# A change to a kernel

A Trainium2 kernel in raw Bass. Each change is traced through the code before it is run; then its result is given, and at the end why.

## The inputs

From the reference program:

~~~python
kernel_name = 'mk_early_fusion_embed_d1_tok_img2048_r4_3ef0eb'
~~~

The reference program's inputs, by name, type and shape:

~~~text
x: float32 [4, 128, 64, 2]
x_txt: int32 [4, 512]
L0_tok_log_dt: float32 [128, 2]
L0_tok_Lambda: float32 [64, 2]
L0_txt_emb_table: float32 [50257, 128]
L0_txt_conv_w: float32 [128, 128, 3]
L0_txt_conv_b: float32 [128]
L0_txt_spos0: float32 [128, 128]
L0_txt_spos1: float32 [128, 128]
L0_attn_q_weight: float32 [512, 512]
L0_attn_k_weight: float32 [512, 512]
L0_attn_v_weight: float32 [512, 512]
L0_attn_o_weight: float32 [512, 512]
L0_attn_q_bias: float32 [512]
L0_attn_k_bias: float32 [512]
L0_attn_v_bias: float32 [512]
L0_attn_o_bias: float32 [512]
L0_ffn_gate_w: float32 [8, 512]
L0_ffn_gate_b: float32 [8]
L0_ffn_w1: float32 [8, 1024, 512]
L0_ffn_b1: float32 [8, 1024]
L0_ffn_w2: float32 [8, 512, 512]
L0_ffn_b2: float32 [8, 512]
~~~

## The kernel

This version passes the check below. Parts that the changes do not touch are left out, as marked.

~~~python
from contextlib import ExitStack
import numpy as np
import concourse.bass as bass
from concourse import mybir
P = 128
F32 = mybir.dt.float32
BF16 = mybir.dt.bfloat16
I32 = mybir.dt.int32
U32 = mybir.dt.uint32
ALU = mybir.AluOpType
ACT = mybir.ActivationFunctionType
AX = mybir.AxisListType
B, H_SSM, N_SSM, L = 4, 128, 64, 512
D_EMB = 128
COMPS = 5
T = COMPS * P
TOK = B * T
TILES = TOK // P
HEADS, HD = 32, 16
CHUNK = 64
NCH = TOK // CHUNK
IT = L // P
# ... lines 23 to 26 left out
STEPS_J, STEPS_I = 32, 16
TRIG = STEPS_J + 2 * STEPS_I
HALF_TURN = np.float32(0.4999998)
class Chain:
    def __init__(self, eng, sem):
        self.eng, self.sem, self.n = eng, sem, 0
    def __call__(self, ins):
        ins.then_inc(self.sem, 1)
        self.n += 1
        self.eng.wait_ge(self.sem, self.n)
def shape_constants():
    c = {}
    c["ident"] = np.eye(P, dtype=np.float32)
    depth = D_EMB // 2
    pos = np.arange(L, dtype=np.float32)[:, None]
    dep = (np.arange(depth, dtype=np.float32)[None, :] / np.float32(depth)).astype(np.float32)
    rates = (np.float32(1.0) / np.power(np.float32(10000.0), dep)).astype(np.float32)
    ang = (pos * rates).astype(np.float32)
    c["posenc"] = np.concatenate([np.sin(ang), np.cos(ang)], axis=-1).astype(np.float32)
    j = np.arange(STEPS_J, dtype=np.float32)
    i = STEPS_J * np.arange(STEPS_I, dtype=np.float32)
    tv = np.concatenate([j, i, i])
    sv = np.concatenate([np.full(STEPS_J, STEPS_J - 1.0), np.full(2 * STEPS_I, float(L - STEPS_J))])
    top = np.arange(P) < N_SSM
    turns = np.zeros((P, 3), np.float32)
    turns[top] = (0.25, 0.25, 0.5)
    turns[~top] = (0.0, 0.5, -0.25)
    c["ssm_steps"] = np.broadcast_to(np.stack([tv, sv]), (P, 2, TRIG)).astype(np.float32)
    quarter = np.broadcast_to(np.array([0.0, np.pi / 2, 0.0], np.float32), (P, 3))
    c["ssm_phase"] = np.stack([turns, turns * np.float32(2 * np.pi), turns + HALF_TURN, turns - HALF_TURN, quarter],
                              axis=1).astype(np.float32)
    half = (np.arange(NCH)[:, None] % 2 == (np.arange(P)[None, :] >= CHUNK)).astype(np.float32)
    own = (np.arange(NCH)[:, None] // 2 == np.arange(TILES)[None, :]).astype(np.float32)
    c["tilesel"] = (half[:, None, :] * own[:, :, None]).astype(np.float32)
    c["batchsel"] = np.ascontiguousarray(c["tilesel"][:T // CHUNK, :COMPS])
    c["expert_no"] = np.arange(EXP_N, dtype=np.float32) - EXP_N
    c["unit_no"], c["col_no"], c["col_spare"] = places()
    c["lane_no"] = np.arange(P, dtype=np.float32)
    c["tile_no"] = np.arange(TILES, dtype=np.float32) + 1
    c["tri"] = (np.arange(P)[:, None] < np.arange(P)[None, :]).astype(np.float32)
    return c
def early_fusion_kernel(nc, a, out):
    ctx = ExitStack()
    with ctx:
        def sb(name, shape, dt=F32, c=ctx):
            return c.enter_context(nc.sbuf_tensor(name, shape, dt))
        def dram(name, shape, dt=F32):
            return nc.dram_tensor(name, shape, dt, kind="Internal").ap()
        d_q = dram("d_q", (3, B * L, T), BF16)
        d_k = dram("d_k", (3, B * L, T), BF16)
        d_v = dram("d_v", (B * HEADS // 4, P, COMPS, 4 * 32))
# ... lines 78 to 88 left out
        identb = sb("identb", [P, P], BF16)
        ones = sb("ones", [P, P])
        hs = sb("hs", [P, TILES, L])
        wTq = [sb(f"wTq{n}", [P, IT, L], BF16) for n in range(4)]
        sw = sb("sw", [P, 4, IT])
        swrow = sb("swrow", [P, 2, L])
# ... lines 95 to 102 stand in the diff
        s_acc = ctx.enter_context(nc.semaphore("residual_out"))
        s_xg = [ctx.enter_context(nc.semaphore(f"rows_gathered{c}")) for c in range(RING)]
        xg = [wTq[c][:].rearrange("p i o -> p (i o)").bitcast(F32).rearrange("p (q x) -> p q x", q=UNIT // P) for c in range(RING)]
        def gather(pool, n):
            for q in range(tiles_in(n)):
                j = first_tile(n) + q
                pool.indirect_dma_start(xg[n % RING][:, q], None, d_x2, bass.IndirectOffsetOnAxis(slot_token[:, j:j + 1], 0)
                                        ).then_inc(s_xg[n % RING], 16)
        def load_expert(sp, n, w, free=lambda k: None):
            e = sp.value_load(unit_e[0:1, n:n + 1], min_val=0, max_val=EXP_N - 1)
            for k, at, end in ((0, 0, 2 * WPART), (1, 2 * WPART, 3 * WPART)):
# ... lines 114 to 120 stand in the diff
        s_sumin, s_rs, s_rout = (ctx.enter_context(nc.semaphore(n)) for n in ("sums_in", "sums_inverted", "inverses_out"))
        s_den = ctx.enter_context(nc.semaphore("context_divided"))
        s_centred = [ctx.enter_context(nc.semaphore(f"context_centred{b}")) for b in range(B)]
        spare = shared[:, 2 * IT * T:]
# ... lines 125 to 132 stand in the diff
        osb = [sb(f"osb{u}", [P, T], c=middle) for u in range(2)]
        s_ost = [ctx.enter_context(nc.semaphore(f"context_out{u}")) for u in range(2)]
        def load_o(sp):
            rows = a["o_wT"].rearrange("(i p) o -> p i o", p=P)
            for k in range(2):
                sp.dma_start(wTo[k], rows[:, k * IT // 2:(k + 1) * IT // 2]).then_inc(s_oin, 16)
            sp.dma_start(bias_o[:], a["L0_attn_o_bias"].partition_broadcast(EARLY * (T // CHUNK))).then_inc(s_oin, 16)
        def load_late_sums(sp):
            for k in range(T // LATE_COLS):
                sp.dma_start(late[k * HEADS:(k + 1) * HEADS], heads[EARLY * HEADS:, HD, k * LATE_COLS:(k + 1) * LATE_COLS]
# ... lines 143 to 147 left out
        def load_context(sp, b):
            for i in range(IT):
                at = (b * IT + i) * (HEADS // IT)
                sp.dma_start(xT4[:, b, i], heads[at:at + HEADS // IT, 0:HD]).then_inc(s_ctx[b], 16)
        def load_inverses(sp, b):
            for i in range(IT):
                at = (b * IT + i) * (HEADS // IT)
                sp.dma_start(den[:, b % 2, i], d_sum[at:at + HEADS // IT].unsqueeze(1).broadcast_to([HEADS // IT, HD, T])
                             ).then_inc(s_ctx[b], 16)
        attend(nc, a, locals())
# ... lines 158 to 163 stand in the diff
    ident, identb, ones, hs, wTq, sw, swrow = (g[n] for n in ("ident", "identb", "ones", "hs", "wTq", "sw", "swrow"))
    mv = g["mv"]
    ctx = ExitStack()
    with ctx:
        def sb(name, shape, dt=F32):
            return ctx.enter_context(nc.sbuf_tensor(name, shape, dt))
        def sem(name):
            return nc.alloc_semaphore(name=name)
# ... lines 172 to 202 left out
        def piece(at, n, *shape):
            v = scratch[:, at * H_SSM:(at + n) * H_SSM]
# ... lines 205 to 211 left out
        PARTS = 4
        CH = H_SSM // PARTS
        ring = sb("ring", [P, 2, 3, CH * TRIG])
        ps = [ctx.enter_context(nc.psum_tensor(f"p1_{i}", [P, 512], F32)) for i in range(8)]
# ... lines 216 to 220 left out
        s_smin, s_exp, s_share, s_sel = (sem(n) for n in ("softmax_maxima", "softmax_exps", "softmax_shares", "softmax_ready"))
# ... lines 222 to 237 left out
        def _(sp):
# ... lines 239 to 241 left out
            for half in range(2):
                rows = slice(half * N_SSM, (half + 1) * N_SSM)
                sp.dma_start(lam[rows, :], a["L0_tok_Lambda"]).then_inc(s_ssmin, 16)
                sp.dma_start(Wc[rows], a["xT"].rearrange("r n c h -> n r c h")).then_inc(s_ssmin, 16)
            sp.dma_start(steps[:], a["ssm_steps"]).then_inc(s_ssmin, 16)
            sp.dma_start(phase[:], a["ssm_phase"]).then_inc(s_ssmin, 16)
            for dst, src in ((ident[:], a["ident"]), (pe_t[:], a["posenc"].rearrange("(t p) d -> p t d", p=P)),
# ... lines 249 to 251 left out
                sp.dma_start(dst, src).then_inc(s_const, 16)
# ... lines 253 to 255 left out
        def _(pool):
            pool.wait_ge(s_ids, 16)
            for t in range(NT):
                pool.indirect_dma_start(emb[:, t], None, a["L0_txt_emb_table"],
                                        bass.IndirectOffsetOnAxis(ids[:, t:t + 1], 0)).then_inc(s_gath, 16)
        @block.scalar
        def _(act):
            chain = Chain(act, c_act)
            def ssm_sines(q):
                X0, X1, X2 = tables(q)
                act.wait_ge(s_ang, q + 1)
                for n, cols in enumerate(BLOCKS):
                    act.activation(X2[:, :, cols], X1[:, :, cols], ACT.Sin, scale=-float(2 * np.pi),
                                   bias=phase[:, 1, n:n + 1]).then_inc(s_sin, 1)
# ... lines 270 to 273 left out
            def ssm_copies(q):
                act.wait_ge(s_kmm, q + 1)
                for n, bank in enumerate(ssm_banks(q)):
                    h = q * CH + 16 * n
                    act.copy(kout[:, h:h + 16], bank[0:B * STEPS_I].rearrange("p (h j) -> p h j", h=16)).then_inc(s_kev, 1)
            def weight_ints(n):
                act.wait_ge(s_wamax, n + 1)
                for o in range(IT):
                    ins = act.activation(wnat[n][:, o], wnat[n][:, o], ACT.Identity, scale=wrs[:, n, o:o + 1],
                                         bias=magic[:, 0:1])
                chain(ins)
                act.activation(wi[n][:], wnat[n], ACT.Identity, bias=magic[:, 1:2]).then_inc(s_wint, 1)
# ... lines 286 to 290 left out
            def softmax_shares(k):
                act.wait_ge(s_share, k + 1)
                act.wait_ge(s_exp, NT * (k + 1))
                for t in range(NT):
                    act.activation(sel[:, t], sel[:, t], ACT.Copy, scale=share[:, k, t:t + 1]).then_inc(s_sel, 1)
# ... lines 296 to 307 left out
            def conv_rows(b):
                act.wait_ge(s_cv, b + 1)
                act.activation(hs[:, b * COMPS + 3], ps[b][:], ACT.Identity, bias=convb[:]).then_inc(s_conv, 1)
            def soft_rows(k, b):
                act.wait_ge(s_tp, (2 + 2 * k) * B + b + 1)
                act.copy(hs[:, b * COMPS + 2 * (k + 1)], ps[4 * k + b][:]).then_inc(s_ev, 1)
            def turned_shares(k, b):
                act.wait_ge(s_tp, (1 + 2 * k) * B + b + 1)
                act.copy(selT[:, b], ps[4 + b][:]).then_inc(s_ev, 1)
            for n in range(4):
                weight_ints(n)
            for n in range(2):
                act.wait_ge(s_swr, IT * (n + 1))
                act.copy(swrow[:, n], ps[6 + n][:]).then_inc(s_swe, 1)
            for n in range(4):
                for i in range(IT):
                    m = n * IT + i
                    act.wait_ge(s_wtp, m + 1)
                    act.copy(wTq[n][:, i], ps[m % 4][:].bitcast(BF16)[:, 0:L]).then_inc(s_wev, 1)
            softmax(0, lambda t: emb[:, t])
            for b in range(B):
                act.wait_ge(s_tp, b + 1)
                act.copy(xT[:, b, 2:], ps[b][:]).then_inc(s_ev, 1)
# ... lines 331 to 356 left out
        def _(pe):
# ... lines 358 to 401 left out
            for b in range(B):
                pe.wait_ge(s_sel, TT * (b + 1))
# ... lines 404 to 418 left out
            for b in range(B):
                pe.wait_ge(s_sel, NT + TT * (b + 1))
# ... lines 421 to 436 left out
        def _(dve):
# ... lines 438 to 548 left out
            for b in range(B):
                dve.scalar_tensor_tensor(emb[:, b * TT:(b + 1) * TT], emb[:, b * TT:(b + 1) * TT],
                                         float(np.sqrt(np.float32(D_EMB))), pe_t[:], ALU.mult, ALU.add).then_inc(s_x, 1)
# ... lines 552 to 587 left out
            rows = hs[:].rearrange("p (c k) l -> p c k l", k=COMPS)[:, :, 0].rearrange("p c (i j) -> p c i j", i=STEPS_I)
# ... lines 589 to 591 left out
class Quantizer:
    NB = T // CHUNK
    def __init__(self, nc, ctx, ident, ones, ps_t, ps_b, tag):
        def sb(name, shape, dt=F32):
            return ctx.enter_context(nc.sbuf_tensor(f"{name}{tag}", shape, dt))
# ... lines 597 to 605 left out
        self.bias_ready = ctx.enter_context(nc.semaphore(f"chunk_bias_ready{tag}"))
        self.centred = ctx.enter_context(nc.semaphore(f"centred{tag}"))
        self.cmax_ready = ctx.enter_context(nc.semaphore(f"chunk_max_ready{tag}"))
        self.cmax_turned = ctx.enter_context(nc.semaphore(f"chunk_max_turned{tag}"))
        self.tmax_ready = ctx.enter_context(nc.semaphore(f"tmax_ready{tag}"))
        self.tmax_spread = ctx.enter_context(nc.semaphore(f"tmax_spread{tag}"))
        self.tmb_copied = ctx.enter_context(nc.semaphore(f"tmax_copied{tag}"))
# ... lines 613 to 623 left out
    def vector(self, dve, chain, b, x, out, done):
# ... lines 625 to 664 left out
        dve.scalar_tensor_tensor(o3, x3, QMAX, wide(self.F[:]), ALU.min, ALU.mult).then_inc(done, 1)
class GroupQuantizer:
    NB = T // CHUNK
    def __init__(self, nc, ctx, ident, ones, ps_t, ps_b, tag, batches, room=None):
        def sb(name, shape, dt=F32):
            return ctx.enter_context(nc.sbuf_tensor(f"{name}{tag}", shape, dt))
        def sem(name):
            return ctx.enter_context(nc.semaphore(f"{name}{tag}"))
# ... lines 673 to 697 left out
    def centre(self, eng, b, x):
        return eng.tensor_tensor(self.chunks(x), self.chunks(x), self.spread(self.ncb[:, :, self.columns(b)]), ALU.add)
    def extremes(self, dve, chain, b, x):
        at = self.columns(b)
        chain(dve.tensor_reduce(self.mx[:, :, at], self.chunks(x), AX.X, ALU.max))
        chain(dve.tensor_reduce(self.mn[:, :, at], self.chunks(x), AX.X, ALU.min))
        chain(dve.tensor_tensor(self.ncb[:, :, at], self.mx[:, :, at], self.mn[:, :, at], ALU.add))
        dve.tensor_scalar(self.ncb[:, :, at], self.ncb[:, :, at], -0.5, None, ALU.mult).then_inc(self.bias_ready, 1)
    def scales(self, dve, chain, k, ready):
# ... lines 707 to 726 left out
        chain(dve.tensor_scalar(bits(self.tp[:]), bits(self.tp[:]), -1.0, float(2 * UNITY), ALU.mult, ALU.add))
# ... lines 728 to 737 left out
    def apply(self, dve, chain, b, x, out, done):
        x4 = self.chunks(x)
        chain(dve.tensor_tensor(x4, x4, self.spread(self.s[:, :, self.columns(b)]), ALU.mult))
        self.round(dve, chain, b, x, out, done)
    def round(self, dve, chain, b, x, out, done):
        at = self.columns(b)
# ... lines 744 to 747 left out
        for i in range(IT):
            ins = dve.scalar_tensor_tensor(o4[:, i], x4[:, i], QMAX, self.F[:, i, at].unsqueeze(2).broadcast_to(
                [P, self.NB, CHUNK]), ALU.min, ALU.mult)
        ins.then_inc(done, 1)
def project(nc, a, g):
    ident, identb, ones, hs, wTq, sw, swrow = (g[n] for n in ("ident", "identb", "ones", "hs", "wTq", "sw", "swrow"))
    d_q, d_k, d_v, mv = g["d_q"], g["d_k"], g["d_v"], g["mv"]
    NB = Quantizer.NB
    ctx = ExitStack()
    with ctx:
        def sb(name, shape, dt=F32):
            return ctx.enter_context(nc.sbuf_tensor(name, shape, dt))
        def sem(name):
            return ctx.enter_context(nc.semaphore(name))
# ... lines 762 to 775 stand in the diff
        D = 4
        flat = xT[:].rearrange("p b i t -> p (b i t)")
        y = flat[:, 0:D * T].rearrange("p (n t) -> p n t", n=D)
        r1 = flat[:, D * T:2 * D * T].rearrange("p (n t) -> p n t", n=D)
        vx = flat[:, 2 * D * T:2 * D * T + 2 * HEADS * 32].rearrange("p (n h c) -> p n h c", n=2, h=HEADS)
        parts = xn[:].rearrange("p n c l -> p (n c l)").bitcast(BF16)[:, 0:D * 3 * T].rearrange("p (n s t) -> p n s t", n=D, s=3)
        ps = ctx.enter_context(nc.psum_tensor("p2", [P, 8, 512], F32))
        turned = ps[0:3 * NCH, 4:6].bitcast(BF16)
# ... lines 784 to 789 left out
        s_bmm, s_bt, s_btt, s_bparts, s_pturn, s_biasT, s_sel = (sem(n) for n in (
# ... lines 791 to 795 left out
        s_qk = [sem(f"qk_out{n}") for n in range(D)]
        s_vmm, s_v, s_ones = sem("v_products"), sem("v_ready"), sem("v_ones")
        s_vout = [sem(f"v_out{n}") for n in range(2)]
        block = ctx.enter_context(nc.Block())
        BANKS = 4
        s_centred = [sem(f"centred_by_{n}") for n in ("gpsimd", "scalar")]
        s_scales, s_gtok = sem("chunk_scales_ready"), sem("token_scales_ready")
        s_steps = sem("chunk_steps_inverted")
        LAST = B - 1
# ... lines 805 to 810 stand in the diff
        def _(sp):
            for n, w in enumerate("qkv"):
                sp.dma_start(wTf[:, n], a[f"{w}_wT"].rearrange("(i p) o -> p i o", p=P)).then_inc(s_in, 16)
                sp.dma_start(bias[:, n], a[f"L0_attn_{w}_bias"].partition_broadcast(NCH)).then_inc(s_in, 16)
            for s in range(3):
                sp.dma_start(chunk_of[s * NCH:(s + 1) * NCH], a["tilesel"]).then_inc(s_in, 16)
            def store_qk(k):
                w, o, b = QK[k]
                sp.wait_ge(s_lo, k + 1)
                dst = (d_q, d_k)[w]
                sp.dma_start(dst[:, b * L + o * P:b * L + (o + 1) * P].rearrange("s p t -> p s t"),
                             parts[:, k % D]).then_inc(s_qk[k % D], 16)
# ... lines 823 to 828 stand in the diff
                    sp.dma_start(d_v[b * HEADS // 4:(b + 1) * HEADS // 4, :, c].rearrange("g p c -> p g c"),
                                 vx[:, r % 2].rearrange("p (g h) c -> p g (h c)", h=4)).then_inc(s_vout[r % 2], 16)
            store_qk(NQ - 2)
            store_qk(NQ - 1)
            for n in range(D):
                sp.wait_ge(s_qk[n], 16 * NQ // D)
            for n in range(2):
                sp.wait_ge(s_vout[n], 8 * TILES)
        @block.scalar
        def _(act):
            act.wait_ge(s_var, 1)
            act.activation(sd[:], mv[:, :, 1], ACT.Sqrt).then_inc(s_std, 1)
            for r in range(TILES):
                b, c = divmod(r, COMPS)
                act.wait_ge(s_turn, r + 1)
# ... lines 844 to 850 stand in the diff
                    x = xT[:, LAST, i, c * CHUNK:(c + 1) * CHUNK]
                    k = LAST * NB + c
                    ins = act.activation(x, x, ACT.Identity, bias=quant.ncb[:, i, k:k + 1])
            ins.then_inc(s_centred[1], 1)
            act.wait_ge(s_scales, 1)
            g = quant.gb[:].rearrange("p (t h) -> p t h", h=2)
            for half in range(2):
                rows = slice(half * CHUNK, (half + 1) * CHUNK)
                act.copy(gtok[rows], g[rows, :, half]).then_inc(s_gtok, 1)
# ... lines 860 to 868 left out
            for n in range(3):
                act.copy(biasT[:, n].rearrange("p i o -> p (i o)"),
                         turned[:, n // 2, n % 2 * L:(n % 2 + 1) * L]).then_inc(s_biasT, 1)
            def mid(k):
                act.wait_ge(s_r1, k + 1)
                act.copy(parts[:, k % D, 1], r1[:, k % D]).then_inc(s_mid, 1)
            for k in range(NQ):
                act.wait_ge(s_y, k + 1)
                if k >= D:
                    act.wait_ge(s_qk[k % D], 16 * (k // D))
                act.copy(parts[:, k % D, 0], y[:, k % D]).then_inc(s_hi, 1)
                if k >= 1:
                    mid(k - 1)
            mid(NQ - 1)
# ... lines 883 to 890 left out
        def _(pe):
# ... lines 892 to 902 left out
            for n in range(3):
                for i in range(IT):
                    mm = pe.matmul(ps[0:NCH, n], quant.ncb[:, i], wTf[:, n, i], start=i == 0, stop=i == IT - 1)
                mm.then_inc(s_bmm, 1)
            for n in range(3):
                pe.wait_ge(s_bt, n + 1)
                for o in range(IT):
                    mm = pe.transpose(ps[:, 3, (n * IT + o) * NCH:(n * IT + o + 1) * NCH], Bt[:, n, o * P:(o + 1) * P],
                                      ident[0:NCH, 0:NCH])
            mm.then_inc(s_btt, 1)
            pe.wait_ge(s_bparts, 3)
            for n in range(3):
                for o in range(IT):
                    at = n % 2 * L + o * P
                    mm = pe.transpose(turned[:, n // 2, at:at + P], bparts[:, n * IT + o].rearrange("p s c -> p (s c)"), identb[:])
            mm.then_inc(s_pturn, 1)
            pe.wait_ge(s_sel, 1)
            pe.wait_ge(s_biasT, 3)
            for k, (w, o, b) in enumerate(QK):
# ... lines 922 to 926 left out
                for at, n in ((0, 512), (512, T - 512)):
                    out = ps[:, bank + at // 512, 0:n]
                    for i in range(IT):
                        pe.matmul(out, wTq[w][:, i, o * P:(o + 1) * P], qF[:, b, i, at:at + n], start=i == 0, stop=False)
                    mm = pe.matmul(out, biasT[:, w, o], chunk_ofb[:, b * COMPS:(b + 1) * COMPS].rearrange(
                        "p r t -> p (r t)")[:, at:at + n], start=False, stop=True)
                mm.then_inc(s_mm, 1)
                for r in rows_after(k):
# ... lines 935 to 940 left out
                    for i in range(IT):
                        pe.matmul(ps[:, bank], qF[:, vb, i, c * P:(c + 1) * P], wTq[2][:, i], start=i == 0, stop=False)
                    pe.matmul(ps[:, bank], chunk_ofb[:, r], biasT[:, 2].rearrange("p i o -> p (i o)"), start=False, stop=True
                              ).then_inc(s_vmm, 1)
        @block.vector
        def _(dve):
# ... lines 947 to 968 left out
            def quantize(b):
                if b in SCALED:
                    dve.wait_ge(s_scaled, SCALED.index(b) + 1)
                    quant.round(dve, chain, b, xT[:, b], qF[:, b], s_q)
                else:
                    dve.wait_ge(s_centred[0], b + 1)
                    quant.apply(dve, chain, b, xT[:, b], qF[:, b], s_q)
            def bias_parts():
                steps = sw[:, 0:3].rearrange("p n o -> p (n o)")
                chain(dve.reciprocal(rsw[:], steps))
                chain(dve.tensor_scalar(sw[:, 0], sw[:, 0], HD ** -0.5, None, ALU.mult))
                dve.wait_ge(s_btt, 1)
                chain(dve.tensor_tensor(bcols[:], ps[:, 3, 0:3 * IT * NCH].rearrange("p (n c) -> p n c", c=NCH),
                                        quant.rg[:].unsqueeze(1).broadcast_to([P, 3 * IT, NCH]), ALU.mult))
                chain(dve.tensor_tensor(bcols[:], bcols[:], rsw[:].unsqueeze(2).broadcast_to([P, 3 * IT, NCH]), ALU.mult))
                for s in range(3):
                    dve.tensor_copy(bparts[:, :, s], bcols[:]).then_inc(s_bparts, 1)
# ... lines 986 to 991 stand in the diff
                dve.wait_ge(s_bmm, n + 1)
                dve.tensor_tensor(Bt[:, n], bias[:, n], ps[0:NCH, n], ALU.subtract).then_inc(s_bt, 1)
            quantize(1)
            bias_parts()
            quantize(2)
# ... lines 997 to 1000 left out
            def rest(k):
                dve.wait_ge(s_hi, k + 1)
                dve.tensor_tensor(r1[:, k % D], y[:, k % D], parts[:, k % D, 0], ALU.subtract).then_inc(s_r1, 1)
            def lo(k):
                dve.wait_ge(s_mid, k + 1)
                dve.tensor_tensor(parts[:, k % D, 2], r1[:, k % D], parts[:, k % D, 1], ALU.subtract).then_inc(s_lo, 1)
            for k, (w, o, b) in enumerate(QK):
                bank = 2 * (k % 2)
                dve.wait_ge(s_mm, k + 1)
                dve.scalar_tensor_tensor(
                    y[:, k % D].rearrange("p (c t) -> p c t", c=NB),
# ... lines 1012 to 1014 left out
                for r in rows_after(k):
                    dve.wait_ge(s_vmm, r + 1)
                    if r >= 2:
                        dve.wait_ge(s_vout[r % 2], 16 * (r // 2))
                    dve.scalar_tensor_tensor(vx[:, r % 2, :, 0:HD], ps[:, 4 + r % 4].rearrange("p (h c) -> p h c", h=HEADS),
# ... lines 1020 to 1025 left out
            rest(NQ - 1)
            lo(NQ - 2)
            lo(NQ - 1)
def attend(nc, a, g):
    d_q, d_k, d_v, d_o, d_sum, ident, sums = (g[n] for n in ("d_q", "d_k", "d_v", "d_o", "d_sum", "ident", "sums"))
# ... lines 1031 to 1033 left out
    load_late_sums, load_o = g["load_late_sums"], g["load_o"]
    GH = 4
    NG = B * HEADS // GH
    KT = T // P
    REST = T - 512
    U1, U2 = GH + 1, (GH + 1) * KT
# ... lines 1040 to 1046 stand in the diff
    LAG = 3
    LEAD = 16
    PUT_AT = 17
    R = 4
    NI = NG // R
    SPLIT_PACE = 5
    ctx = ExitStack()
    with ctx:
        def sb(name, shape, dt=F32):
            return ctx.enter_context(nc.sbuf_tensor(name, shape, dt))
        def sem(name):
# ... lines 1058 to 1064 stand in the diff
        nm = [sb(f"nm{u}", [P, GH * KT]) for u in range(2)]
        nmT = [sb(f"nmT{u}", [GH * KT, P], BF16) for u in range(2)]
        osb = g["osb"]
        stage = xT4[:].rearrange("p b i t -> p (b i t)")
        wf = [stage[:, u * IT * L:(u + 1) * IT * L] for u in range(2)]
        wsplit = [stage[:, (2 + u) * IT * L:(3 + u) * IT * L].bitcast(BF16) for u in range(2)]
# ... lines 1071 to 1079 stand in the diff
        s_oev = sem("context_copied")
        s_ost = g["s_ost"]
        s_wf, s_wst = ([sem(f"{n}{u}") for u in range(2)] for n in ("expert_part_in", "expert_part_out"))
        s_wsp = sem("expert_part_split")
        c_dve = sem("p3_dve_chain")
# ... lines 1085 to 1094 stand in the diff
            return sbank[(s + U2 * (c % R)) % len(sbank)]
        def behind(bank, units, c, s):
            at = (R + c % R) * units + s
            return next(d for d in range(1, at) if bank(*divmod(at - d, units)) == bank(c, s))
# ... lines 1099 to 1120 stand in the diff
                sp.wait_ge(s_s, U2 * num(i, c))
                sp.wait_ge(s_pv, KT * num(i, c) + 1)
                load(i, c + R - 1)
            with sp.Fori(0, NI - 2) as i:
                for c in range(1, R + 1):
                    step(i, c)
            heads = d_o.rearrange("g (h r) t -> (g h) r t", r=32)
            for c in range(1, R + 1):
                if c == 1:
                    for u in range(2):
                        sp.wait_ge(s_ost[u], 8 * EARLY * HEADS // GH + 1)
                    sp.dma_start(sums[0:EARLY * HEADS], heads[0:EARLY * HEADS, HD]).then_inc(s_sumin, 16)
# ... lines 1133 to 1146 left out
                    sp.wait_ge(s_den, 1)
                    load_inverses(sp, 2)
            for c in range(1, R + 1):
                store(NI - 1, c - 1)
                if c == 1:
                    sp.wait_ge(s_s, U2 * num(NI - 1, 1))
# ... lines 1153 to 1159 stand in the diff
                pool.dma_start(wf[n % 2].rearrange("p (i o) -> p i o", i=IT), src.rearrange("(i p) o -> p i o", p=P)
                               ).then_inc(s_wf[n % 2], 16)
            load(0)
            load(1)
            for n in range(3 * EXP_N):
                u, (e, k) = n % 2, divmod(n, 3)
# ... lines 1166 to 1181 left out
        def _(pe):
            def first_pass(i, c, slot, static=False, turn=TURN):
                u, n, d = c % R, M1 * num(i, c) + slot, behind(first_bank, M1, c, slot)
# ... lines 1185 to 1187 left out
                if slot == turn:
                    if static and c == 0:
                        pe.transpose(out[0:GH * KT, 0:P], ident[:, 0:GH * KT], ident[:]).then_inc(s_m, 1)
                        return
                    pe.wait_ge(s_nmr, num(i, c))
                    pe.transpose(out[0:GH * KT, 0:P], nm[(c - 1) % 2][:], ident[:]).then_inc(s_m, 1)
                    return
                if slot == 0:
                    pe.wait_ge(s_ld[u], 16 * LOADS * (i + c // R + 1))
                qt, h = divmod(slot - (slot > TURN), U1)
                q = slice(qt * P, (qt + 1) * P)
                if h < GH:
                    mm = pe.matmul(out, qs[u][0:STACK, h, q], ks[u][0:STACK, h, 0:512], start=True, stop=True)
                else:
                    for h in range(GH):
                        mm = pe.matmul(out[:, h * REST:(h + 1) * REST], qs[u][0:STACK, h, q], ks[u][0:STACK, h, 512:T],
                                       start=True, stop=True)
                mm.then_inc(s_m, 1)
            def second_pass(i, c, s, static=False):
                u, n, d = c % R, U2 * num(i, c) + s, behind(second_bank, U2, c, s)
                if not static or n >= d:
                    pe.wait_ge(s_p, n - d + 1)
                if s == 0:
                    pe.wait_ge(s_nm[c % 2], 16 * (R // 2 * i + c // 2 + 1))
                kt, h = divmod(s, U1)
                out = ps[:, second_bank(c, s)]
                k = slice(kt * P, (kt + 1) * P)
                if h < GH:
                    mm = pe.matmul(out, ks[u][:, h, k], qs[u][:, h, 0:512], start=True, stop=True)
                else:
                    for h in range(GH):
                        mm = pe.matmul(out[:, h * REST:(h + 1) * REST], ks[u][:, h, k], qs[u][:, h, 512:T],
                                       start=True, stop=True)
                mm.then_inc(s_s, 1)
            def add_values(i, c, kt):
                u = c % R
                pe.wait_ge(s_p, U2 * num(i, c) + U1 * (kt + 1))
                if kt == 0:
                    pe.wait_ge(s_oev, num(i, c))
                src = pT[(u + kt) % 2]
                for at, n in PIECES:
                    for h in range(GH):
                        rows = slice(32 * h, 32 * h + 32)
                        col = 512 * h + at if at < 512 else 512 * GH + REST * h
                        mm = pe.matmul(pv[rows, at:at + n], vs[u][:, kt, rows], src[:, col:col + n],
                                       start=kt == 0, stop=kt == KT - 1, tile_position=(0, 32 * h))
                mm.then_inc(s_pv, 1)
            def group(i, c, static=False, following=2):
                ahead = [(c + 1, slot) for slot in range(LEAD, M1)] if following >= 1 else []
                ahead += [(c + 2, slot) for slot in range(LEAD)] if following >= 2 else []
                for s in range(U2):
                    for cc, slot in ahead[s * M1 // U2:(s + 1) * M1 // U2]:
                        first_pass(i, cc, slot)
                    if following == 1 and s == M1 - LEAD + 3:
                        first_pass(i, c + 2, 0, turn=0)
                    second_pass(i, c, s, static)
                    kt, after = divmod(s - LAG - (U1 - 1), U1)
                    if after == 0:
                        if kt >= 0:
# ... lines 1247 to 1259 stand in the diff
                    group(i, c)
            for c in range(1, R):
                group(NI - 1, c, following=min(2, R - 1 - c))
            add_values(NI - 1, R - 1, KT - 1)
        @block.vector
        def _(dve):
            def turned(i, c, slot=TURN):
                dve.wait_ge(s_m, M1 * num(i, c) + slot + 1)
                dve.tensor_copy(nmT[(c - 1) % 2][:], ps[0:GH * KT, first_bank(c, slot), 0:P]).then_inc(s_mfree, 1)
            def maxima(i, c):
                u, base = c % 2, M1 * num(i, c)
                for slot in range(M1):
# ... lines 1272 to 1276 left out
                    dve.wait_ge(s_m, base + slot + 1)
                    if h < GH:
                        dve.tensor_reduce(mxa[u][:, h, qt:qt + 1], bank, AX.X, ALU.max, negate=True).then_inc(s_mfree, 1)
                    else:
                        dve.tensor_reduce(mxb[u][:, :, qt], bank.rearrange("p (h k) -> p h k", h=GH),
                                          AX.X, ALU.max, negate=True).then_inc(s_mfree, 1)
# ... lines 1283 to 1289 stand in the diff
                for c in range(R):
                    maxima(i, c)
            for c in range(R):
                maxima(NI - 2, c)
                if c >= 2:
                    part = sums[0:EARLY * HEADS, (c - 2) * T // 2:(c - 1) * T // 2]
                    dve.wait_ge(s_sumin, 16)
                    dve.reciprocal(part, part).then_inc(s_rs, 1)
            for c in range(R):
                maxima(NI - 1, c)
            turned(NI - 1, R, slot=0)
# ... lines 1301 to 1306 left out
        def _(act):
            def exps(i, c, s):
                u, n = c % 2, U2 * num(i, c) + s
                kt, h = divmod(s, U1)
                if h == 0:
                    act.wait_ge(s_pv, KT * num(i, c) + kt)
                act.wait_ge(s_s, n + 1)
                dst = pT[(u + kt) % 2][:, 512 * h:512 * (h + 1)]
                act.activation(dst, ps[:, second_bank(c, s)], ACT.Exp).then_inc(s_p, 1)
            def copy_context(i, c):
                u = c % 2
                act.wait_ge(s_pv, KT * (num(i, c) + 1) + 1)
                act.wait_ge(s_ost[u], 16 * (R // 2 * i + c // 2) + 1)
                act.copy(osb[u][:], pv[:, 0:T]).then_inc(s_oev, 1)
            def put_max(i, c, at=TURN):
                u = c % 2
                act.wait_ge(s_mfree, M1 * (num(i, c) + 1) + at + 1)
                act.dma_start(qs[c % R][MROW:MROW + 1].rearrange("p h (k t) -> p (h k) t", k=KT),
                              nmT[u][:]).then_inc(s_nm[u], 16)
            def group(i, c, first=False, put=TURN):
                for s in range(U2):
                    exps(i, c, s)
                    if s == CTX_AT and not first:
# ... lines 1330 to 1335 stand in the diff
                for c in range(1, R + 1):
                    group(i, c)
            for c in range(1, R):
                group(NI - 1, c, put=None if c + 1 == R else TURN if c + 2 < R else 0)
            copy_context(NI - 1, R - 1)
UNIT = 256
RING = 3
# ... lines 1343 to 1354 left out
def places():
    unit, col, spare = [], [], []
    pairs, ones = 0, 2 * DOUBLES
    for n in range(UNITS):
        at = pairs if tiles_in(n) == 2 else ones
        unit.append(at)
        col.extend(range(at, at + tiles_in(n)))
        spare.extend(TOK + P + P * q for q in range(tiles_in(n)))
        pairs, ones = (at + 2, ones) if tiles_in(n) == 2 else (pairs, at + 1)
    return tuple(np.array(x, np.float32) for x in (unit, col, spare))
def route(nc, a, g):
# ... lines 1366 to 1371 left out
    load_inverses, store_late_inverses, wTo, bias, s_oin = (g[n] for n in (
        "load_inverses", "store_late_inverses", "wTo", "bias_o", "s_oin"))
    LATE_PARTS = T // LATE_COLS
    unit_e, slot_token, slot_row, slot_prob = g["unit_e"], g["slot_token"], g["slot_row"], g["slot_prob"]
    NB = GroupQuantizer.NB
    NE = EARLY * NB
    ctx = ExitStack()
    with ctx:
        def sb(name, shape, dt=F32):
            return ctx.enter_context(nc.sbuf_tensor(name, shape, dt))
        def sem(name):
            return ctx.enter_context(nc.semaphore(name))
        qF = sb("qF4", [P, 2, IT, T], BF16)
        Bt = [sb("Bt_early", [NE, L]), sb("Bt_last", [NB, L])]
# ... lines 1386 to 1449 left out
        def _(sp):
            def put_bias(k):
                sp.wait_ge(s_bt, 2 * k + 1)
                rows, at = (d_bias[0:EARLY - 1], NB) if k == 0 else (d_bias[EARLY - 1:B - 1], 0)
                sp.dma_start(rows.rearrange("b c h l -> (b c h) l"), Bt[k][at:]).then_inc(s_bout[k], 16)
# ... lines 1455 to 1465 left out
            for dst, src in ((gw[:], a["gate_wT"].rearrange("(i p) e -> p i e", p=P)),
# ... lines 1467 to 1473 left out
                sp.dma_start(dst, src).then_inc(s_rin, 16)
# ... lines 1475 to 1510 left out
        def _(act):
# ... lines 1512 to 1539 left out
            def copy_turned(r):
# ... lines 1541 to 1543 left out
                act.copy(x2T[:, r % 2].rearrange("p i t -> p (i t)"), ps[:, 4 + r % 2]).then_inc(s_x2T, 1)
# ... lines 1545 to 1558 left out
        def _(pe):
# ... lines 1560 to 1585 left out
            def rows(b, which):
# ... lines 1587 to 1645 left out
        def _(dve):
            chain = Chain(dve, c_dve)
            def prepare(k, q, batches):
                q.scales(dve, chain, 0, s_scales[k])
                for half in range(2):
                    part = slice(half * CHUNK, (half + 1) * CHUNK)
                    dve.tensor_copy(gtok[part, batches[0] * COMPS:(batches[-1] + 1) * COMPS],
                                    q.gb[part].rearrange("p (t h) -> p t h", h=2)[:, :, half]).then_inc(s_gtok, 1)
                dve.wait_ge(s_bmm, k + 1)
                dve.tensor_tensor(Bt[k][:], bias[0:q.n], ps[0:q.n, 3], ALU.subtract).then_inc(s_bt, 1)
                if k == 0:
# ... lines 1657 to 1661 left out
                    dve.scalar_tensor_tensor(Bs, Bt[0][0:NB], steps, swrow[0:NB, 0], ALU.mult, ALU.mult).then_inc(s_bt, 1)
# ... lines 1663 to 1749 left out
            tiles8, first, limit, jump, odd_from = (e[:] for e in e8)
# ... lines 1751 to 1768 left out
            dve.tensor_scalar(unit_e[:], ue[:], float(EXP_N - 1), None, ALU.min).then_inc(s_unit, 1)
# ... lines 1770 to 1824 left out
def experts(nc, a, g):
# ... lines 1826 to 1830 left out
    ctx = ExitStack()
    with ctx:
        def sb(name, shape, dt=F32):
            return ctx.enter_context(nc.sbuf_tensor(name, shape, dt))
        def sem(name):
            return ctx.enter_context(nc.semaphore(name))
# ... lines 1837 to 1868 left out
        def _(sp):
# ... lines 1870 to 1876 left out
            def load_biases(n):
# ... lines 1878 to 1881 left out
                sp.dma_start(b1[c][:], a["b1P"][bass.ds(e, 1)].rearrange("e p (s o) -> p (e s) o", s=2)).then_inc(s_b[c], 16)
# ... lines 1883 to 1908 left out
        def _(pe):
            def num(i, c):
                return RING * i + c
            def turn(i, c):
                pe.wait_ge(s_xl, num(i, c) + 1)
# ... lines 1914 to 1918 left out
            def unit(i, c, first=False, last=False):
                n, rows, tiles = num(i, c), rows_in(c), range(tiles_in(c))
# ... lines 1921 to 1962 left out
        def _(act):
            def copy_rows(n):
                act.wait_ge(s_tx, first_tile(n) + 1)
                act.copy(x[n % RING][:, :, :, 0:P], turned[0]).then_inc(s_xa, 1)
            def split_hi(n):
# ... lines 1968 to 1971 left out
                act.copy(xs[c][:, 0:tiles_in(n), 0], xg[c][:, 0:tiles_in(n)]).then_inc(s_xh, 1)
# ... lines 1973 to 1975 left out
            for n in range(NU):
                c, rows = n % RING, rows_in(n)
                act.wait_ge(s_bs, 2 * (n + 1))
                for o in range(IT):
                    act.wait_ge(s_g1, IT * n + o + 1)
                    act.activation(sg[o % 2][:, 0:rows], ps[:, 2 + o, 0:rows], ACT.Sigmoid, scale=1.702,
                                   bias=b1s[c][:, 0, o:o + 1]).then_inc(s_sg, 1)
# ... lines 1983 to 1985 left out
                    act.copy(y[c][:, o, 0, 0:rows], yf[o % 2][:, 0:rows]).then_inc(s_yh, 1)
# ... lines 1987 to 1997 left out
        def _(dve):
# ... lines 1999 to 2011 left out
            for n in range(NU):
                c, rows = n % RING, rows_in(n)
# ... lines 2014 to 2017 left out
                for o in range(IT):
# ... lines 2019 to 2025 left out
                    dve.tensor_tensor(y[c][:, o, 1, 0:rows], made, y[c][:, o, 0, 0:rows], ALU.subtract).then_inc(s_yl, 1)
# ... lines 2027 to 2071 left out
~~~

## The check

Each version is built for the chip and then run in the instruction-level simulator with its race detector on. The run must end, and the outputs must be finite and agree with the reference within bounds. A version can fail by a data race, a semaphore race, a deadlock, NaN or inf, wrong values, a read of memory that it has not written, or a refusal by the build. The simulator fills memory that was never written with NaN and refuses most reads of bytes that still belong to an earlier tile.

## Change 1, to the kernel above

~~~diff
--- before.py
+++ after.py
@@ -95,8 +95,21 @@
         mv = sb("mv", [P, TILES, 2])
         with nc.cleanup_on_exit():
             build_rows(nc, a, locals())
+        shared = sb("shared", [P, 3 * IT * L])
+        middle = ctx.enter_context(ExitStack())
+        first = sb("first", [P, 2 * 4 * T // 2 + COMPS * 4 * 32], c=middle)
+        first_q, first_k = (first[:, n * 2 * T:(n + 1) * 2 * T].bitcast(BF16).rearrange("p (h t) -> p h t", h=4) for n in range(2))
+        first_v = first[:, 4 * T:].rearrange("p (k c) -> p k c", k=COMPS)
+        s_first = ctx.enter_context(nc.semaphore("first_group_in"))
+        def load_group(sp, n, q, k, v, done):
+            rows = n * (4 * HD)
+            for at, (q_part, k_part) in enumerate(PARTS):
+                part_rows = slice(at * HD, (at + 1) * HD)
+                for dst, src, part in ((q, d_q, q_part), (k, d_k, k_part)):
+                    sp.dma_start(dst[part_rows].rearrange("p h t -> p (h t)"),
+                                 src[part, bass.ds(rows, 4 * HD)].rearrange("(c h) t -> c (h t)", h=4)).then_inc(done, 16)
+            sp.dma_start(v, d_v[bass.ds(n, 1)].rearrange("o p k c -> p (o k) c")).then_inc(done, 16)
         project(nc, a, locals())
-        shared = sb("shared", [P, 3 * IT * L])
         den = shared[:, 0:2 * IT * T].rearrange("p (n i t) -> p n i t", n=2, i=IT)
         w_first = shared[:].bitcast(BF16)
         s_w = [[ctx.enter_context(nc.semaphore(f"expert_weights{k}_in{c}")) for k in (1, 2)] for c in range(RING)]
@@ -114,7 +127,6 @@
                 free(k)
                 sp.dma_start(w[:, at:end], d_w[bass.ds(e, 1), :, at:end].rearrange("e p w -> p (e w)")
                              ).then_inc(s_w[n % RING][k], 16)
-        middle = ctx.enter_context(ExitStack())
         xT4 = sb("xT4", [P, B, IT, T], c=middle)
         sums = sb("sums", [B * HEADS, T], c=middle)
         s_ctx = [ctx.enter_context(nc.semaphore(f"context_in{b}")) for b in range(B)]
@@ -125,8 +137,7 @@
         late = spare[:, 0:LATE_COLS]
         quant = GroupQuantizer(nc, middle, ident, ones, None, None, "_ctx", EARLY, room=spare[:, LATE_COLS:])
         heads = d_o.rearrange("g (h r) t -> (g h) r t", r=32)
-        first_q, first_k = (sb(f"{n}s0", [P, 4, T], BF16, c=middle) for n in "qk")
-        wTo = [x[:].rearrange("p h t -> p (h t)").bitcast(F32)[:, 0:IT // 2 * L].rearrange("p (i o) -> p i o", o=L)
+        wTo = [x.rearrange("p h t -> p (h t)").bitcast(F32)[:, 0:IT // 2 * L].rearrange("p (i o) -> p i o", o=L)
                for x in (first_q, first_k)]
         bias_o = sb("bias_o", [EARLY * (T // CHUNK), L], c=middle)
         s_oin = ctx.enter_context(nc.semaphore("o_inputs_in"))
@@ -158,6 +169,7 @@
         route(nc, a, locals())
         middle.close()
         experts(nc, a, locals())
+PARTS = [(0, 0), (0, 1), (0, 2), (1, 0), (1, 1), (2, 0)]
 EARLY = B - 1
 LATE_COLS = T * HEADS // P
 def build_rows(nc, a, g):
@@ -762,14 +774,15 @@
         xT = sb("xT2", [P, B, IT, T])
         qF = sb("qF2", [P, B, IT, T], BF16)
         xn = sb("xn", [P, 2, COMPS, L])
-        wTf = sb("wTf", [P, 3, IT, L])
+        wTf = g["shared"][:].rearrange("p (n i o) -> p n i o", n=3, i=IT)
         bias = sb("bias", [NCH, 3, L])
-        Bt = sb("Bt", [NCH, 3, L])
+        Bt = bias
         bcols = sb("bcols", [P, 3 * IT, NCH])
         bparts = sb("bparts", [P, 3 * IT, 3, NCH], BF16)
         biasT = sb("biasT", [3 * NCH, 3, IT, P], BF16)
         rsw = sb("rsw", [P, 3 * IT])
-        chunk_of = sb("chunk_of", [3 * NCH, TILES, P])
+        chunk_of = qF[0:3 * NCH].rearrange("p b i t -> p (b i t)")[:, 0:2 * TILES * P].bitcast(F32).rearrange(
+            "p (r t) -> p r t", r=TILES)
         chunk_ofb = sb("chunk_ofb", [3 * NCH, TILES, P], BF16)
         bst = sb("bst", [P, B, 6])
         sd = sb("sd", [P, TILES])
@@ -805,6 +818,7 @@
         SCALED = (2, 3)
         QK = [(w, o, b) for w in range(2) for b in range(B) for o in range(IT)]
         NQ = len(QK)
+        FIRST_AT = NQ - 4
         def rows_after(k):
             return range(k * TILES // NQ, (k + 1) * TILES // NQ)
         @block.sync
@@ -823,6 +837,12 @@
             for k in range(NQ):
                 if k >= 2:
                     store_qk(k - 2)
+                if k == FIRST_AT:
+                    for n in range(D):
+                        sp.wait_ge(s_qk[n], 16 * (NQ // 2 + IT) // D)
+                    for n in range(2):
+                        sp.wait_ge(s_vout[n], 16 * ((COMPS + 1 - n) // 2))
+                    g["load_group"](sp, 0, g["first_q"], g["first_k"], g["first_v"], g["s_first"])
                 for r in rows_after(k):
                     sp.wait_ge(s_v, r + 1)
                     b, c = divmod(r, COMPS)
@@ -844,7 +864,7 @@
                 act.copy(xT[:, b, :, c * P:(c + 1) * P],
                          ps[:, r % BANKS].rearrange("p (i t) -> p i t", i=IT)).then_inc(s_xT, 1)
             act.wait_ge(s_in, INPUTS)
-            act.copy(chunk_ofb[:], chunk_of[:]).then_inc(s_sel, 1)
+            act.copy(chunk_ofb[:], chunk_of).then_inc(s_sel, 1)
             act.wait_ge(quant.bias_ready, B)
             for i in range(IT):
                 for c in range(NB):
@@ -986,6 +1006,7 @@
                     if s < 2:
                         dve.wait_ge(s_bparts, s + 1)
                         chain(dve.tensor_tensor(bcols[:], bcols[:], bparts[:, :, s], ALU.subtract))
+            dve.wait_ge(s_sel, 1)
             quantize(0)
             dve.wait_ge(s_in, INPUTS)
             for n in range(3):
@@ -1040,7 +1061,7 @@
     M1 = U2 + 1
     TURN = 4
     STACK, MROW = 6 * HD, 6 * HD
-    PARTS = [(0, 0), (0, 1), (0, 2), (1, 0), (1, 1), (2, 0)]
+    ONE_ONE = float(np.array([0x3F803F80], np.uint32).view(np.float32)[0])
     LOADS = 2 * len(PARTS) + 1
     PIECES = [(0, 512), (512, T - 512)]
     CTX_AT = 3
@@ -1058,7 +1079,7 @@
             return ctx.enter_context(nc.semaphore(name))
         qs = [g["first_q"]] + [sb(f"qs{u}", [P, GH, T], BF16) for u in range(1, R)]
         ks = [g["first_k"]] + [sb(f"ks{u}", [P, GH, T], BF16) for u in range(1, R)]
-        vs = [sb(f"vs{u}", [P, KT, GH * 32]) for u in range(R)]
+        vs = [g["first_v"]] + [sb(f"vs{u}", [P, KT, GH * 32]) for u in range(1, R)]
         pT = [sb(f"pT{n}", [P, GH * T]) for n in range(2)]
         mxa = [sb(f"mxa{u}", [P, GH, KT]) for u in range(2)]
         mxb = [sb(f"mxb{u}", [P, GH, KT]) for u in range(2)]
@@ -1071,9 +1092,9 @@
         ps = ctx.enter_context(nc.psum_tensor("p3", [P, 8, 512], F32))
         mbank, sbank = [0, 1, 2], [3, 4, 5]
         pv = ps[:, 6:8].rearrange("p n t -> p (n t)")
-        s_setv, s_setg = sem("stacks_set_vector"), sem("stacks_set_gpsimd")
+        s_set = sem("stacks_set")
         swrow = g["swrow"]
-        s_ld = [sem(f"group_in{u}") for u in range(R)]
+        s_ld = [g["s_first"]] + [sem(f"group_in{u}") for u in range(1, R)]
         s_m, s_mfree, s_nmr = sem("max_scores"), sem("max_taken"), sem("neg_max_ready")
         s_nm = [sem(f"neg_max_in_stack{u}") for u in range(2)]
         s_s, s_p, s_pv = sem("scores"), sem("probs"), sem("values_added")
@@ -1085,10 +1106,12 @@
         block = ctx.enter_context(nc.Block())
         def num(i, c):
             return R * i + c
-        def set_stacks(eng, which, done):
-            for u in which:
-                eng.memset(qs[u][STACK:P], 0.0).then_inc(done, 1)
-                eng.memset(ks[u][STACK:P], 1.0).then_inc(done, 1)
+        def words(x):
+            return x[STACK:P].rearrange("p h t -> p (h t)").bitcast(F32)
+        def set_stacks(eng, done):
+            for u in range(R):
+                eng.memset(words(qs[u]), 0.0).then_inc(done, 1)
+                eng.memset(words(ks[u]), ONE_ONE).then_inc(done, 1)
         def first_bank(c, s):
             return mbank[(s + M1 * (c % R)) % len(mbank)]
         def second_bank(c, s):
@@ -1099,22 +1122,15 @@
         @block.sync
         def _(sp):
             def load(i, c):
-                n, u = num(i, c), c % R
-                rows = n * (GH * HD)
-                for at, (q_part, k_part) in enumerate(PARTS):
-                    part_rows = slice(at * HD, (at + 1) * HD)
-                    for dst, src, part in ((qs, d_q, q_part), (ks, d_k, k_part)):
-                        sp.dma_start(dst[u][part_rows].rearrange("p h t -> p (h t)"),
-                                     src[part, bass.ds(rows, GH * HD)].rearrange("(c h) t -> c (h t)", h=GH)
-                                     ).then_inc(s_ld[u], 16)
-                sp.dma_start(vs[u][:], d_v[bass.ds(n, 1)].rearrange("o p k c -> p (o k) c")).then_inc(s_ld[u], 16)
+                u = c % R
+                g["load_group"](sp, num(i, c), qs[u], ks[u], vs[u][:], s_ld[u])
             def store(i, c):
                 u = c % 2
                 sp.wait_ge(s_oev, num(i, c) + 1)
                 sp.dma_start(d_o[bass.ds(num(i, c), 1)].rearrange("o p t -> p (o t)"), osb[u][:]).then_inc(s_ost[u], 16)
             for u in range(2):
                 sp.sem_inc(s_ost[u], 1)
-            for c in range(R):
+            for c in range(1, R):
                 load(0, c)
             def step(i, c):
                 store(i, c - 1)
@@ -1153,7 +1169,8 @@
                     load_o(sp)
         @block.gpsimd
         def _(pool):
-            set_stacks(pool, (2, 3), s_setg)
+            set_stacks(pool, s_set)
+            pool.wait_ge(s_set, 2 * R)
             def load(n):
                 e, k = divmod(n, 3)
                 src = a["w1T"][e, k] if k < 2 else a["w2T"][e]
@@ -1247,13 +1264,12 @@
                             add_values(i, c, kt)
                         elif not static:
                             add_values(i, c - 1, KT - 1)
-            pe.wait_ge(s_setv, 4)
-            pe.wait_ge(s_setg, 4)
             pe.sem_inc(s_pv, 1)
             for slot in range(M1):
                 first_pass(0, 0, slot, static=True)
             for slot in range(LEAD):
                 first_pass(0, 1, slot, static=True)
+            pe.wait_ge(s_set, 2 * R)
             group(0, 0, static=True)
             with pe.Fori(0, NI - 1) as i:
                 for c in range(1, R + 1):
@@ -1283,7 +1299,6 @@
                 dve.wait_ge(s_mfree, base + M1)
                 dve.tensor_tensor(nm[u][:], mxa[u][:].rearrange("p h k -> p (h k)"),
                                   mxb[u][:].rearrange("p h k -> p (h k)"), ALU.min).then_inc(s_nmr, 1)
-            set_stacks(dve, (0, 1), s_setv)
             chain = Chain(dve, c_dve)
             chain(dve.reciprocal(swrow[:, 0], swrow[:, 1]))
             with dve.Fori(0, NI - 2) as i:
@@ -1330,6 +1345,7 @@
                         copy_context(i, c - 1)
                     if s == PUT_AT and put is not None:
                         put_max(i, c + 1, at=put)
+            act.wait_ge(s_set, 2 * R)
             put_max(0, 0)
             group(0, 0, first=True)
             with act.Fori(0, NI - 1) as i:
~~~

### Trace

1. Hunks in order.
   - `shared` moves before `project`. `middle` opens early with `first` (4T+640 fp32 words), its views `first_q`, `first_k`, `first_v`, semaphore `s_first` and helper `load_group`.
   - The later `middle` and the two `s0` buffers go; `wTo` uses the views.
   - `PARTS` becomes a module name.
   - In `project`, `wTf` becomes a view of `shared`, `Bt` becomes `bias`, and `chunk_of` becomes a view of `qF`.
   - `FIRST_AT` is added, and SP loads group 0 at that trip.
   - ScalarE copies `chunk_of`; VectorE waits `s_sel` before `quantize(0)`.
   - In `attend`: `ONE_ONE`, `vs[0]`, `s_set`, `s_ld[0]`, `set_stacks` on fp32 words, `load` through the helper, initial loads from c=1, all memsets on GpSimd, a moved wait on PE, and new waits on ScalarE and GpSimd.

2. Views of `first`. T = 640, so the width is 2560+640 = 3200 words. `first_q` is words 0:1280, that is 2560 bf16 = 4 x 640. `first_k` is 1280:2560. `first_v` is 2560:3200 = 5 x 128. The shapes match the old buffers and nothing overlaps. `PARTS` is looked up when `load_group` runs; `build_rows` has its own local `PARTS = 4`, which does not leak. `locals()` is taken at the call to `project`, after all these names exist.

3. Does the early load read `d_q` and `d_k` after they are written? Group 0 reads rows 0:64 of each part. QK index is 16w+4b+o, so rows 0:128 come from k=0 (q) and k=16 (k). At k=28, stores 0 to 26 are issued. The wait is `16 * (NQ // 2 + IT) // D` = 16*20/4 = 80 on each of four semaphores, five stores each: slot 0 covers k=0,4,8,12,16. Could increments of a sixth store fill the 80 while the fifth is in flight? ScalarE does `act.wait_ge(s_qk[k % D], 16 * (k // D))` before writing part 0 for k, and `store_qk` waits `s_lo`, which follows that through `s_hi`, `s_r1`, `s_mid`. So one store per semaphore is in flight, and 80 means k=16 to 19 have landed. The Trainium skill's DMA page, on why a DMA increments its semaphore by 16, warns about two DMAs in flight on one semaphore; that case does not arise here.

4. Same question for `d_v[0]`, which needs r=0..4. The wait for n=0 is 16*(6//2) = 48, covering r=0,2,4; for n=1 it is 16*(5//2) = 32, covering r=1,3. By k=28 rows below 28*20//32 = 17 are issued, so neither wait can hang. VectorE waits `s_vout[r % 2]` at 16*(r//2) before refilling `vx`, so stores are serial per semaphore. Later stores go to other rows of `d_q`/`d_k` or to `d_v` groups 24 and up; no overlap with group 0.

5. Count on `s_first`. `load_group` issues 2*6+1 = 13 DMAs, 208 in all. PE waits `16 * LOADS * (i + c // R + 1)` = 208 at i=0, c=0. The next user is `load(0, 4)` in `step(0, 1)`, bringing it to 416, which is the wait at c=4. The old c=0 load is gone (`range(1, R)`), so there is no double count. That reload is still behind `s_s` and `s_pv`. SP does not wait for `s_first` in `project`; the destination `first` belongs to `middle`, so no tensor made while `middle` is open takes its bytes, and the reader waits.

6. `wTf` over `shared`: 3*4*512 words, exactly the tensor. Printed later users are `den`, `w_first`, `late` and the quantizer room, all built after `project` returns. No printed prefetch into `shared` occurs during `project`.

7. `Bt = bias`. VectorE computes `Bt[:, n]` from `bias[:, n]` and PSUM, equal dtype and address, once per n after `s_in`. PE transposes slice n after `s_bt` n+1. No slice is read as bias after being overwritten.

8. `chunk_of` over `qF`. 3*NCH = 120 partitions; 2*20*128 = 5120 bf16 of 10240 per row, which is exactly batches 0 and 1. DMA fills it, ScalarE waits `s_in` at `INPUTS` and copies to `chunk_ofb`, raising `s_sel`. Can `quantize(0)` or `quantize(1)` overwrite it early? `dve.wait_ge(s_sel, 1)` precedes both on VectorE, and PE reads `chunk_ofb`, not the view. Does the wait hang? ScalarE's copy precedes its wait on `bias_ready` and needs only the transposes of `xn` and the inputs, none of which needs `qF`. Lines 947 to 968 are left out; the printed writers of `qF` are only the `quantize` calls.

9. Stack rows. `words` gives partitions 96:128, 1280 fp32 words. 0x3F803F80 is two bf16 ones and is exact as an fp32 value; the zero word is two bf16 zeros. GpSimd on SBUF is legal, and partitions 96:128 belong to cores 6 and 7. The `first_q` memset may run beside a group load still in flight, which covers only rows 0:96 of `first_q`; disjoint.

10. Who waits for the eight memsets? All use `s_set`, and every wait is for 2*R = 8, the whole total.
    - PE's first passes now run before the wait, but read `0:STACK`, rows 0 to 95.
    - `second_pass` reads all 128 rows, and `pe.wait_ge(s_set, 2 * R)` stands before `group(0, 0, static=True)`.
    - ScalarE's `put_max` writes row 96 of `qs`, which a late memset could zero; `act.wait_ge(s_set, 2 * R)` precedes the first, and ScalarE's program order puts every later one behind it.
    - The removed waits `s_setv` and `s_setg` covered these rows. GpSimd depends on nothing before its memsets, so no cycle forms.

11. Space per partition. In `project`: `wTf` 24576 moves to `shared`, `Bt` saves 6144, `chunk_of` saves 10240, `first` adds 12800; net -3584. `attend` nets zero. `route` keeps `first_v`, +2560 bytes; its total cannot be formed from the printed lines. One semaphore is added in `project`, and in `attend` the two set semaphores become one.

12. `wTo` takes `x.rearrange` on views: 1024 of 1280 words, as before. `load_o` stands in the final unrolled part, and its place is unchanged. `vs[0]` is indexed as the tensors are.

13. Forecast. The riskiest new access is group 0's read of `d_q`, `d_k` and `d_v` inside `project`, closed by the `s_qk` wait at 80 and the `s_vout` waits at 48 and 32. The overlay on `qF` is closed by the `s_sel` wait. No printed line leads to a fault; the remaining risk is the 2560 bytes in `route` and unprinted users of `qF`. A pass is expected.

Verdict before the run: it passes the check (chance of passing: 84 in 100).

### Result

The version passed the check.

## Why change 1 passed

A near version failed with a data race:

~~~text
RaceCondition: Serialization hazard (Pool instruction with Q7 core 0 writing SBUF partitions 96-111 then Pool instruction with Q7 core 6 writing SBUF partitions 96-111): the earlier instruction is Pool instruction #33 and engine Pool is only synchronized with Pool instructions through #25 when the current instruction issues; two Q7 cores both reading, or both writing, the same 16 SBUF partitions at the same time can corrupt data and hang the Pool engine (seen on trn2 hardware). Make the Pool engine wait for the earlier instruction's completion before it issues the current one.
Earlier instruction:
[cut]
~~~

From that version to this one:

~~~diff
--- before.py
+++ after.py
@@ -1171,4 +1171,5 @@
         def _(pool):
             set_stacks(pool, s_set)
+            pool.wait_ge(s_set, 2 * R)
             def load(n):
                 e, k = divmod(n, 3)
~~~

The place most easily broken is GpSimd's own queue. `set_stacks` now runs all eight memsets there (`range(R)`, two each), on `[STACK:P]`, partitions 96 to 127. By the settled rule, cores count from the operand's start, so core 0 writes 96-111. A Pool instruction starting at partition 0 gives 96-111 to core 6. Nothing on the queue itself holds the second until the first completes; the GPSIMD page says consecutive Pool instructions are no barrier between cores.

The line that closes this is `pool.wait_ge(s_set, 2 * R)`, directly after `set_stacks`. It asks for 2*4 = 8, the whole total. The near version differs only by lacking it, and its message names exactly this pair of cores, both writing 96-111, with Pool synchronised only through #25 against #33. Likely #33 is a memset, and the later instruction is one in the left-out Pool loop that makes `wsplit`; the message as cut names neither.

In the kernel before the change, four Pool memsets stood without such a wait. There PE held `pe.wait_ge(s_setg, 4)` ahead of all its products, so a Pool wait on later progress would likely inherit it; the deciding lines are left out. The change moves PE's wait behind the first passes. The rule comes from the message; the page supports only that consecutive Pool instructions are no barrier between cores.

On a chip. No chip run of this version is shown, and a pass in the simulator leaves that open.

The trace in hindsight. The forecast was right, but by a list that missed the decisive line: step 10 asks who waits for the memsets and tests only PE and ScalarE, never Pool's own `pool.wait_ge(s_set, 2 * R)`. Step 9 is false: "partitions 96:128 belong to cores 6 and 7"; with a start of 96 they are cores 0 and 1. That error hides the clash with core 6 of a full-width Pool instruction. The other counts recompute: 80, 48 and 32, 208 and 416, 120 partitions, -3584 bytes. The pass settles the doubts of step 13 for the check: the 2560 bytes in `route` fit, and unprinted users of `qF` raise no fault. Step 8 and step 11 rested partly on left-out lines.

To carry over. When memsets starting at a high partition move onto GpSimd, count cores from that start and check that Pool itself waits for their completion before a Pool instruction with another start writes the same 16 partitions.
